# A change to a kernel

A Trainium2 kernel in raw Bass. Each change is traced through the code before it is run; then its result is given, and at the end why.

## The inputs

From the reference program:

~~~python
kernel_name = 'mk_seq_postln_d1_jaxref_r8_890d24'
_drawn_inputs = setup_inputs
def setup_inputs(seed: int=0):
    np.random.seed(seed)
    _w = jnp.asarray
    def _L0_attn_setup():
        import jax, jax.numpy as jnp
        import numpy as np
        B, S, HID = (2, 256, 256)
        NH, D_NOPE, D_ROPE, D_Q, D_V, LORA = (16, 128, 64, 192, 128, 64)
        SCALE = D_Q ** (-0.5)
        EPS = 1e-06
        def _rms_norm(x, weight, eps=EPS):
            xf = x.astype(jnp.float32)
            var = jnp.mean(xf * xf, axis=-1, keepdims=True)
            return (weight * (xf * jax.lax.rsqrt(var + eps))).astype(x.dtype)
        def _rotate_half(x):
            half = x.shape[-1] // 2
            return jnp.concatenate([-x[..., half:], x[..., :half]], axis=-1)
        key = jax.random.key(seed)
        ks = jax.random.split(key, 5)
        return {'hidden_states': jax.random.normal(ks[0], (B, S, HID), dtype=jnp.float32), 'Wq': jax.random.normal(ks[1], (NH * D_Q, HID), dtype=jnp.float32) * 0.02, 'Wkva': jax.random.normal(ks[2], (LORA + D_ROPE, HID), dtype=jnp.float32) * 0.02, 'kv_a_norm_weight': jnp.ones((LORA,), dtype=jnp.float32), 'Wkvb': jax.random.normal(ks[3], (NH * (D_NOPE + D_V), LORA), dtype=jnp.float32) * 0.02, 'Wo': jax.random.normal(ks[4], (HID, NH * D_V), dtype=jnp.float32) * 0.02, 'cos': jnp.ones((1, D_ROPE), dtype=jnp.float32), 'sin': jnp.zeros((1, D_ROPE), dtype=jnp.float32)}
    _L0_attn_in = _L0_attn_setup()
    def _L0_ffn_setup():
        import jax, jax.numpy as jnp
        import numpy as np
        DIM_IN = 256
        DIM_HIDDEN = 1024
        key = jax.random.key(seed)
        k_x, k_g, k_u, k_d = jax.random.split(key, 4)
        s_in = 1.0 / np.sqrt(DIM_IN)
        s_hid = 1.0 / np.sqrt(DIM_HIDDEN)
        x = jax.random.normal(k_x, (4, 256, DIM_IN), dtype=jnp.float32)
        w_gate = jax.random.uniform(k_g, (DIM_HIDDEN, DIM_IN), jnp.float32, -s_in, s_in)
        w_up = jax.random.uniform(k_u, (DIM_HIDDEN, DIM_IN), jnp.float32, -s_in, s_in)
        w_down = jax.random.uniform(k_d, (DIM_IN, DIM_HIDDEN), jnp.float32, -s_hid, s_hid)
        return {'x': x, 'w_gate': w_gate, 'w_up': w_up, 'w_down': w_down}
    _L0_ffn_in = _L0_ffn_setup()
    _d = {'L0_attn_hidden_states': _L0_attn_in['hidden_states'], 'L0_attn_Wq': _L0_attn_in['Wq'], 'L0_attn_Wkva': _L0_attn_in['Wkva'], 'L0_attn_kv_a_norm_weight': _L0_attn_in['kv_a_norm_weight'], 'L0_attn_Wkvb': _L0_attn_in['Wkvb'], 'L0_attn_Wo': _L0_attn_in['Wo'], 'L0_attn_cos': _L0_attn_in['cos'], 'L0_attn_sin': _L0_attn_in['sin'], 'L0_ffn_w_gate': _L0_ffn_in['w_gate'], 'L0_ffn_w_up': _L0_ffn_in['w_up'], 'L0_ffn_w_down': _L0_ffn_in['w_down']}
    _x0 = _d['L0_attn_hidden_states']
    _d['L0_attn_hidden_states'] = jax.random.normal(jax.random.fold_in(jax.random.key(seed), 1), (8, 256, 256), dtype=_x0.dtype)
    del _x0
    return _d
def setup_inputs(seed=0):
    import zlib
    import numpy as np
    out = dict(_drawn_inputs(seed))
    spreads = {'L0_attn_kv_a_norm_weight': (1.0, 0.6),
     'L0_attn_cos': (1.0, 0.6),
     'L0_attn_sin': (0.0, 0.8)}
    factors = {'L0_attn_Wq': 8.0}
    for name, (base, spread) in spreads.items():
        noise = np.random.default_rng([zlib.crc32(name.encode()), seed]).standard_normal(out[name].shape)
        drawn = base * np.exp(spread * noise) if base else spread * noise
        out[name] = jnp.asarray(drawn.astype(out[name].dtype))
    for name, factor in factors.items():
        out[name] = (out[name] * factor).astype(out[name].dtype)
    return out
~~~

## The kernel

This version passes the check below. Parts that the changes do not touch are left out, as marked.

~~~python
from contextlib import ExitStack
import concourse.bass as bass
from concourse import mybir
from concourse.alu_op_type import AluOpType as ALU
F32 = mybir.dt.float32
F32R = mybir.dt.float32r
ACT = mybir.ActivationFunctionType
P = 128
NB, S, HID = 8, 256, 256
NH, NOPE, ROPE, DV, LORA = 16, 128, 64, 128, 64
DQ = NOPE + ROPE
FF = 1024
NT = S // P
NC = HID // P
NP = NH // 2
# ... lines 16 to 19 left out
MASKED = -3.0e38
TOP = 3.4e38
SLOTS = 6
SLOT = 896
# ... lines 24 to 66 stand in the diff
            return ctx.enter_context(nc.sbuf_tensor(name, shape, dt))
        def pb(name, shape):
            return ctx.enter_context(nc.psum_tensor(name, shape, F32))
        def sem(name):
# ... lines 71 to 78 stand in the diff
        normw = sb("normw", [P, LORA])
        mhalf = sb("mhalf", [P, 2])
        stage = sb("stage", [P, SLOTS, SLOT])
        wkva_raw = sb("wkva_raw", [P, HID])
# ... lines 83 to 85 left out
        wot = sb("wot", [P, 2, HID])
        b_hi = sb("b_hi", [P, NP, HID], F32R)
        b_lo = sb("b_lo", [P, NP, HID], F32R)
        ff_hi = [sb(f"{n}_hi", [P, NC, FF], F32R) for n in ("gate", "up")] + [sb("down_hi", [P, NJ, HID], F32R)]
        ff_lo = [sb(f"{n}_lo", [P, NC, FF], F32R) for n in ("gate", "up")] + [sb("down_lo", [P, NJ, HID], F32R)]
        x_in = sb("x_in", [P, NT, HID])
        x_res = sb("x_res", [P, NT, HID])
        xt = sb("xt", [P, NC, S])
        xt_hi = sb("xt_hi", [P, NC, S], F32R)
        xt_lo = sb("xt_lo", [P, NC, S], F32R)
        ckv = sb("ckv", [P, NT, P])
        squares = sb("squares", [P, NT, LORA])
        ssq = sb("ssq", [P, NT])
        msq = sb("msq", [P, NT])
        rms = sb("rms", [P, NT])
# ... lines 101 to 103 left out
        c_parts = sb("c_parts", [P, NT, 2, LORA], F32R)
# ... lines 105 to 115 left out
        ot_hi = sb("ot_hi", [P, NP, S], F32R)
        ot_lo = sb("ot_lo", [P, NP, S], F32R)
        res = sb("res", [P, NT, HID])
        stats = sb("stats", [P, NT, 6])
# ... lines 120 to 122 left out
        x1 = sb("x1", [P, NT, HID])
# ... lines 124 to 135 left out
        x_in_loaded, x_res_loaded, small_loaded = sem("x_in_loaded"), sem("x_res_loaded"), sem("small_loaded")
        wkva_loaded = sem("wkva_loaded")
# ... lines 138 to 140 left out
        rope_chain, rope_ready = sem("rope_chain"), sem("rope_ready")
# ... lines 142 to 148 left out
        o_done, o_low_ready, o_sum_ready, ot_hi_ready, ot_ready = (
            sem("o_done"), sem("o_low_ready"), sem("o_sum_ready"), sem("ot_hi_ready"), sem("ot_ready"))
# ... lines 151 to 154 left out
        out_half, x1_ready, y_ready, y_free = sem("out_half"), sem("x1_ready"), sem("y_ready"), sem("y_free")
# ... lines 156 to 158 left out
        def plan():
# ... lines 160 to 162 left out
            def add(part, events, slope):
                for kind, arg, k in events:
                    if k is None:
                        continue
                    before = [(e, now[k, e]) for e in ("act", "dve")
                              if last_use[k] and e in READERS[last_use[k]]]
                    now["full", k] += 1
                    for e in READERS[kind]:
                        now[k, e] += 1
                    last_use[k] = kind
# ... lines 173 to 179 stand in the diff
            for key, use in uses.items():
                if key[0] == "middle":
                    use[4].update(growth)
            for i in now:
                now[i] = start[i] + growth[i] * (NB - 2)
            add("last", in_order(LAST), lambda i: 0)
            add("epilogue", EPILOGUE, lambda i: 0)
            return uses
        uses = plan()
        class Use:
            def __init__(self, part, kind, arg, b):
                self.bank, self.before, self.filled, self.after, self.growth = uses[part, kind, arg]
                self.b = b
                self.ps = bank[self.bank]
            def value(self, count, i):
                grow = self.growth[i]
                return self.b * grow + (count - grow) if grow else count
            def wait_free(self, pe):
                for e, count in self.before:
                    pe.wait_ge(read[self.bank, e], self.value(count, (self.bank, e)))
            def wait_full(self, eng):
                eng.wait_ge(full[self.bank], self.value(self.filled, ("full", self.bank)))
            def wait_read(self, eng, e):
                eng.wait_ge(read[self.bank, e], self.value(self.after[e], (self.bank, e)))
            @property
            def is_full(self):
                return full[self.bank]
            def read_by(self, e):
                return read[self.bank, e]
        def done(b, s, more=0):
            return b * NP + (s + 1 + more)
# ... lines 211 to 213 left out
        def after(b, s, n):
            return (b, s + n) if s + n < NP else (b + 1, s + n - NP)
        def run(eng, prologue, step, epilogue):
# ... lines 217 to 231 stand in the diff
        def follows(b, s, n):
            return not (isinstance(b, int) and b * NP + s + n >= NB * NP)
        a_of = {n: i for i, n in enumerate(LOADS)}
        def slot_of(kind, arg):
            return stage[:, a_of[kind, arg] % SLOTS, :], slot_loaded[a_of[kind, arg] % SLOTS]
        N_DMAS = {"A": 4, "B": 2, "F": 1}
        def slot_count(kind, arg):
            n = a_of[kind, arg]
            return 16 * sum(N_DMAS[k] for k, _ in LOADS[n % SLOTS:n + 1:SLOTS])
        block = ctx.enter_context(nc.Block())
        @block.sync
        def _(sp):
            def load_x(b):
                sp.dma_start(x_in[:, :, :], x[b].rearrange("(t p) c -> p t c", p=P)).then_inc(x_in_loaded, 16)
            def load_res(b):
                sp.dma_start(x_res[:, :, :], x[b].rearrange("(t p) c -> p t c", p=P)).then_inc(x_res_loaded, 16)
            def store_y(b):
                sp.wait_ge(y_ready, b + 1)
                sp.dma_start(out[b].rearrange("(t p) c -> p t c", p=P), y[:, :, :]).then_inc(y_free, 16)
            def load_weights(n):
                kind, i = LOADS[n]
                to, loaded = slot_of(kind, i)
                if n >= SLOTS:
                    k, j = LOADS[n - SLOTS]
                    part = "prologue" if ("prologue", k, j) in uses else "first"
                    Use(part, k, j, 0).wait_full(sp)
                if kind == "A":
                    heads = wq.rearrange("(h r) c -> r h c", r=DQ)[:, 2 * i:2 * i + 2, :]
                    kv = wkvb.rearrange("(h r) c -> r h c", r=NOPE + DV)[0:NOPE, 2 * i:2 * i + 2, :]
                    sp.dma_start(to[:, 0:512].rearrange("p (h c) -> p h c", h=2), heads[0:NOPE]).then_inc(loaded, 16)
                    sp.dma_start(to[:, 512:640].rearrange("p (h c) -> p h c", h=2), kv).then_inc(loaded, 16)
                    for h in range(2):
                        sp.dma_start(to[h * ROPE:(h + 1) * ROPE, 640:896], heads[NOPE:DQ, h, :]).then_inc(loaded, 16)
                elif kind == "B":
                    kv = wkvb.rearrange("(h r) c -> r h c", r=NOPE + DV)[NOPE:NOPE + DV, 2 * i:2 * i + 2, :]
                    cols = wo[:, 2 * i * DV:2 * (i + 1) * DV].rearrange("(o p) c -> p o c", p=P)
                    sp.dma_start(to[:, 0:512].rearrange("p (o c) -> p o c", o=2), cols).then_inc(loaded, 16)
                    sp.dma_start(to[:, 512:640].rearrange("p (h c) -> p h c", h=2), kv).then_inc(loaded, 16)
                else:
                    which, jj = divmod(i, 4)
                    if which < 2:
                        w = (w_gate, w_up)[which].rearrange("(j p) c -> p j c", p=P)[:, 2 * jj:2 * jj + 2, :]
# ... lines 274 to 279 stand in the diff
                    Use("prologue", "XT", 0, 0).wait_full(sp)
                    load_x(1)
                if n == 5:
                    load_res(0)
            Use("first", "XT", 1, 0).wait_full(sp)
            load_x(2)
            with sp.Fori(1, NB - 2) as b:
                Use("middle", "OUT", 1, b).wait_read(sp, "dve")
                load_res(b)
                Use("middle", "XT", 1, b).wait_full(sp)
                load_x(b + 2)
                store_y(b - 1)
            Use("middle", "OUT", 1, NB - 2).wait_read(sp, "dve")
            load_res(NB - 2)
            store_y(NB - 3)
            Use("last", "OUT", 1, NB - 1).wait_read(sp, "dve")
            load_res(NB - 1)
            store_y(NB - 2)
            store_y(NB - 1)
            sp.wait_ge(y_free, 16 * (NB + 1))
        @block.tensor
        def _(pe):
            def three(ps, w_hi, w_lo, m_hi, m_lo, start, stop):
                nc.tensor.matmul(ps, w_hi, m_hi, start=start, stop=False)
                nc.tensor.matmul(ps, w_hi, m_lo, start=False, stop=False)
                return nc.tensor.matmul(ps, w_lo, m_hi, start=False, stop=stop)
            def transposes(b, s):
                for h in range(2):
                    pe.wait_ge(prob_ready[h], done(b, s))
# ... lines 309 to 312 left out
            def queries(b, s):
# ... lines 314 to 316 left out
                if isinstance(b, int) and b == 0:
                    part = "prologue" if s < 3 else "first"
                    Use(part, "A", s, 0).wait_read(pe, "dve")
                for h in range(2):
                    n = 2 * s + h
                    for c in range(NC):
                        last = three(q_ps[:, h, :], a_hi[:, c, n, :], a_lo[:, c, n, :], xt_hi[:, c, :],
                                     xt_lo[:, c, :], c == 0, c == NC - 1)
                last.then_inc(q_done, 1)
            def scores(b, s):
                pe.wait_ge(q_lo_ready, done(b, s))
                i = s % 2
                for h in range(2):
                    nc.tensor.matmul(s_ps[h][:, 0:P], q0[:, i, h, :], kt[:, :], start=True, stop=True)
                    three(s_ps[h][:, P:3 * P], q1_hi[:, i, h, :], q1_lo[:, i, h, :], kt_hi[:, :], kt_lo[:, :],
                          True, True).then_inc(s_done[h], 1)
            def values(b, s):
                for h in range(2):
                    pe.wait_ge(pt_lo_ready[h], done(b, s))
                if s == 0:
                    pe.wait_ge(c_parts_ready, b + 1)
                if not (isinstance(b, int) and b == 0 and s == 0):
                    pe.wait_ge(o_sum_ready, done(b, s, -1))
                for k in range(NT):
                    cols = slice(0, S) if k == 0 else slice(S, S + P)
                    for pt in (pt_hi, pt_lo):
# ... lines 343 to 361 stand in the diff
                    if t == 0:
                        pe.wait_ge(h_ready, (b - 1) * NJ + (j + 1))
                    last = three(ps[:, 0:HID], h_hi[:, j, cols], h_lo[:, j, cols], ff_hi[2][:, j, :],
# ... lines 365 to 380 stand in the diff
                    use.wait_free(pe)
                    down(b, use.ps, arg, range(AHEAD[part]))
# ... lines 383 to 389 stand in the diff
                    pe.wait_ge(x_in_loaded, (nb + 1) * 16)
                    if part == "prologue":
                        pe.wait_ge(ident_ready, 1)
                    for c in range(NC):
                        for t in range(NT):
                            last = nc.tensor.transpose(ps[:, c * S + t * P:c * S + (t + 1) * P],
                                                       x_in[:, t, c * P:(c + 1) * P], ident[:, :])
                elif kind == "WKVA":
                    pe.wait_ge(wkva_loaded, 16)
                    pe.wait_ge(rope_ready, 2)
                    for c in range(NC):
# ... lines 401 to 406 stand in the diff
                        for c in range(NC):
                            last = nc.tensor.matmul(ps[:, t * P:(t + 1) * P], xt[:, c, t * P:(t + 1) * P],
                                                    wkvat[:, c, :], start=(c == 0), stop=(c == NC - 1))
                elif kind == "KT":
                    pe.wait_ge(c_ready, b + arg + 1)
                    for t in range(NT):
                        last = nc.tensor.transpose(ps[:, t * P:(t + 1) * P], ckv[:, t, :], ident[:, :])
                elif kind == "A":
                    w, loaded = slot_of("A", arg)
                    pe.wait_ge(loaded, slot_count("A", arg))
                    for c in range(NC):
                        for h in range(2):
                            nc.tensor.matmul(ps[:, c * S + h * LORA:c * S + h * LORA + P],
                                             w[:, h * HID + c * P:h * HID + (c + 1) * P],
                                             w[:, 512 + h * LORA:512 + h * LORA + P], start=True, stop=True)
                        last = nc.tensor.matmul(ps[:, c * S + P:(c + 1) * S], w[:, 640 + c * P:640 + (c + 1) * P],
                                                ropet[:, :, :], start=True, stop=True)
                elif kind == "WOT":
                    w, loaded = slot_of("B", arg)
                    pe.wait_ge(loaded, slot_count("B", arg))
                    for h in range(2):
                        for o in range(NC):
                            last = nc.tensor.transpose(ps[:, h * HID + o * P:h * HID + (o + 1) * P],
                                                       w[:, o * 256 + h * P:o * 256 + (h + 1) * P], ident[:, :])
                elif kind == "B":
                    w, _ = slot_of("B", arg)
                    for h in range(2):
                        last = nc.tensor.matmul(ps[:, h * HID:(h + 1) * HID], w[:, 512:640], wot[:, h, :],
                                                start=True, stop=True)
                elif kind == "F":
                    w, loaded = slot_of("F", arg)
                    pe.wait_ge(loaded, slot_count("F", arg))
                    for j in range(2):
                        for c in range(2):
                            at = c * 256 + j * P if arg < 8 else j * 256 + c * P
                            src = j * 256 + c * P if arg < 8 else c * 256 + j * P
                            last = nc.tensor.transpose(ps[:, at:at + P], w[:, src:src + P], ident[:, :])
                elif kind == "X1T":
                    pe.wait_ge(x1_ready, b)
                    for c in range(NC):
                        for t in range(NT):
                            last = nc.tensor.transpose(ps[:, c * S + t * P:c * S + (t + 1) * P],
                                                       x1[:, t, c * P:(c + 1) * P], ident[:, :])
                elif kind == "GU":
                    if arg == 0:
                        Use(part, "X1T", 0, b).wait_read(pe, "dve")
                    cols = slice(arg * P, (arg + 1) * P)
                    for g in range(2):
# ... lines 455 to 465 stand in the diff
                event("A", 2, "prologue", 0)
# ... lines 467 to 472 stand in the diff
                    if s == NP - 1:
                        Use(part, "KT", 1, b).wait_read(pe, "dve")
                    scores(*after(b, s, 1))
                if follows(b, s, 2):
                    queries(*after(b, s, 2))
                for e in ahead:
                    event(*e)
                values(b, s)
                for e in with_last(behind, leave):
                    event(*e)
            def epilogue(events):
                for e in events:
                    event(*e)
            run(pe, prologue, step, epilogue)
        @block.scalar
        def _(act):
            def copy(to, of):
                return nc.scalar.activation(to, of, ACT.Copy)
            def pt_high(b, s, h):
                act.wait_ge(t_done[h], done(b, s))
                copy(pt_hi[:, h, :], t_ps[h][:, 0:3 * P]).then_inc(pt_hi_ready[h], 1)
            def q_parts(b, s):
                act.wait_ge(q_done, done(b, s))
                copy(q0[:, s % 2, :, :], q_ps[:, :, 0:P])
                copy(q1_hi[:, s % 2, :, :], q_ps[:, :, P:S]).then_inc(q_act_ready, 1)
            def exps(b, s, h):
                act.wait_ge(max_ready[h], done(b, s))
# ... lines 500 to 504 left out
            def o_low_half(b, s):
                act.wait_ge(o_done, done(b, s))
                copy(o_low[:, :, :], o_ps[LORA:P, :, :]).then_inc(o_low_ready, 1)
            def event(kind, arg, part, b):
                if kind == "XSPLIT":
                    if part != "prologue":
                        act.wait_ge(q_done, done(b, NP - 1))
# ... lines 512 to 515 left out
                use = Use(part, kind, arg, b)
                ps = use.ps
                use.wait_full(act)
                if kind == "XT":
                    last = copy(xt[:, :, :], ps[:, :])
                elif kind == "CKV":
                    copy(ckv[:, :, :], ps[:, 0:NT * P]).then_inc(use.read_by("act"), 1)
                    use.wait_read(act, "act")
# ... lines 524 to 528 left out
                elif kind == "KT":
                    copy(kt[:, :], ps[:, 0:P])
                    last = copy(kt_hi[:, :], ps[:, 0:S])
                elif kind == "A":
# ... lines 533 to 535 left out
                elif kind == "WOT":
                    last = copy(wot[:, :, :], ps[:, :])
                elif kind == "B":
                    for h in range(2):
                        rows = slice(h * LORA, (h + 1) * LORA)
                        last = copy(b_hi[rows, arg, :], ps[rows, h * HID:(h + 1) * HID])
                elif kind == "F":
# ... lines 543 to 548 left out
                elif kind == "X1T":
                    last = copy(x1t_hi[:, :, :], ps[:, :])
                elif kind == "GU":
                    if arg >= 2:
                        Use(part, "GU", arg - 2, b).wait_read(act, "dve")
# ... lines 554 to 570 stand in the diff
                event("A", 2, "prologue", 0)
# ... lines 572 to 577 stand in the diff
                if follows(b, s, 1):
                    for h in range(2):
                        exps(*after(b, s, 1), h)
                if follows(b, s, 2):
                    q_parts(*after(b, s, 2))
                for e in ahead:
                    event(*e)
                o_low_half(b, s)
                for e in with_last(behind, leave):
                    event(*e)
            def epilogue(events):
                for e in events:
                    event(*e)
            run(act, prologue, step, epilogue)
        @block.vector
        def _(dve):
            tt, stt = nc.vector.tensor_tensor, nc.vector.scalar_tensor_tensor
            def low(to, of, high):
                return tt(to, of, high.bitcast(F32), ALU.subtract)
            def pt_low(b, s, h):
                dve.wait_ge(pt_hi_ready[h], done(b, s))
                low(pt_lo[:, h, :], t_ps[h][:, 0:3 * P], pt_hi[:, h, :]).then_inc(pt_lo_ready[h], 1)
            def maxima(b, s, h):
                hold(dve, s_done[h], done(b, s), dve_passed)
                for t, cols in ((0, slice(0, P)), (1, slice(P, 3 * P))):
                    last = nc.vector.tensor_tensor_reduce(
                        out=prob[:, h, cols], in0=s_ps[h][:, cols], in1=mask[:, (1 - t) * P:2 * P], scale=-SCALE,
                        scalar=TOP, op0=ALU.add, op1=ALU.min, accum_out=nmax[:, h, t:t + 1])
                last.then_inc(max_ready[h], 1)
            def row_reciprocals(b, s, h):
                dve.wait_ge(exp_ready[h], done(b, s))
                nc.vector.reciprocal(rrow[:, h, :], rowsum[:, h, :]).then_inc(rrow_ready[h], 1)
            def q_low(b, s):
                dve.wait_ge(q_act_ready, done(b, s))
                low(q1_lo[:, s % 2, :, :], q_ps[:, :, P:S], q1_hi[:, s % 2, :, :]).then_inc(q_lo_ready, 1)
            def o_add(b, s):
                dve.wait_ge(o_low_ready, done(b, s))
                if not (isinstance(b, int) and b == 0 and s == 0):
                    dve.wait_ge(ot_ready, done(b, s, -1))
# ... lines 617 to 628 stand in the diff
                    last = nc.vector.bn_aggr(moments[:, t, :], stats[:, t, :])
                last.then_inc(ln_chain, 1)
                dve.wait_ge(ln_chain, n * 2 + 2)
                nc.vector.tensor_scalar(vareps[:, :], moments[:, :, 1], LN_EPS, None, ALU.add).then_inc(vareps_ready, 1)
            def ln_scale(n, to, ready):
                dve.wait_ge(rstd_ready, n + 1)
                for t in range(NT):
                    last = nc.vector.tensor_scalar(to[:, t, :], res[:, t, :], moments[:, t, 0:1], rstd[:, t:t + 1],
                                                   ALU.subtract, ALU.mult)
                last.then_inc(ready, 1)
            def ln2_scale(f):
                dve.wait_ge(y_free, f * 16 + 16)
                ln_scale(f * 2 + 1, y, y_ready)
            def event(kind, arg, part, b):
                if kind == "XSPLIT":
                    dve.wait_ge(xt_hi_ready, b + arg + 1)
                    low(xt_lo[:, :, :], xt[:, :, :], xt_hi[:, :, :]).then_inc(xt_lo_ready, 1)
                elif kind == "CNORM":
                    dve.wait_ge(rms_ready, b + arg + 1)
                    for t in range(NT):
                        last = stt(ckv[:, t, 0:LORA], ckv[:, t, 0:LORA], rms[:, t:t + 1], normw[:, :], ALU.mult,
                                   ALU.mult)
                    last.then_inc(c_ready, 1)
                elif kind == "CKV":
# ... lines 653 to 666 stand in the diff
                ps = use.ps
                if kind == "WKVA":
                    use.wait_full(dve)
                    last = nc.vector.tensor_copy(wkvat[:, :, :], ps[:, 0:NC * P])
                else:
                    use.wait_read(dve, "act")
                if kind == "KT":
                    last = low(kt_lo[:, :], ps[:, 0:S], kt_hi[:, :])
                elif kind == "A":
# ... lines 676 to 679 left out
                elif kind == "B":
                    for h in range(2):
                        rows = slice(h * LORA, (h + 1) * LORA)
                        last = low(b_lo[rows, arg, :], ps[rows, h * HID:(h + 1) * HID], b_hi[rows, arg, :])
                elif kind == "F":
                    which, jj = divmod(arg, 4)
                    if which < 2:
                        cols = slice(jj * 256, (jj + 1) * 256)
                        last = low(ff_lo[which][:, :, cols], ps[:, :].rearrange("p (c j) -> p c j", c=2),
                                   ff_hi[which][:, :, cols])
# ... lines 690 to 692 left out
                elif kind == "X1T":
                    last = low(x1t_lo[:, :, :], ps[:, :].rearrange("p (c s) -> p c s", c=NC), x1t_hi[:, :, :])
                elif kind == "GU":
                    i = arg % 2
                    stt(act_g[:, i, :], act_g[:, i, :], 1.0, ps[:, 0:S], ALU.add, ALU.mult).then_inc(gated, 1)
                    dve.wait_ge(gated, (b - 1) * NJ + (arg + 1))
                    if arg >= 2:
                        dve.wait_ge(h_ready, (b - 1) * NJ + (arg - 1))
# ... lines 701 to 719 stand in the diff
                event("A", 2, "prologue", 0)
                dve.wait_ge(mask_ready, 1)
                for h in range(2):
                    maxima(0, 0, h)
# ... lines 724 to 729 stand in the diff
                if follows(b, s, 1):
                    for h in range(2):
                        maxima(*after(b, s, 1), h)
                if left:
                    event(*left)
                if s == 0 and not isinstance(b, int):
                    ln2_scale(b - 2)
                if s == 2 and part != "first":
                    ln_scale((b - 1) * 2, x1, x1_ready)
# ... lines 739 to 743 left out
                for e in ahead:
                    event(*e)
                o_add(b, s)
                for e in behind:
                    event(*e)
            def epilogue(events):
# ... lines 750 to 756 stand in the diff
        @block.gpsimd
        def _(pool):
            def keep(to, of):
                return nc.gpsimd.tensor_scalar(to, of, 1.0, 1.0, ALU.mult, ALU.mult)
            def normalise(b, s, h):
                hold(pool, rrow_ready[h], done(b, s), pool_passed)
                for t, cols in ((0, slice(0, P)), (1, slice(P, 3 * P))):
                    last = nc.gpsimd.tensor_scalar(prob[:, h, cols], prob[:, h, cols], rrow[:, h, t:t + 1], 1.0,
                                                   ALU.mult, ALU.mult)
                last.then_inc(prob_ready[h], 1)
            def o_split(b, s):
                pool.wait_ge(o_sum_ready, done(b, s))
                if not (isinstance(b, int) and b == 0):
                    if s == 0:
                        pool.wait_ge(out_half, b)
                    if s == NP // 2:
                        Use("middle", "OUT", 1, b).wait_full(pool)
                pool.sem_inc(pool_passed, 1)
                keep(ot_hi[:, s, :], o_sum[:, :]).then_inc(ot_hi_ready, 1)
                pool.wait_ge(ot_hi_ready, done(b, s))
                nc.gpsimd.tensor_tensor(ot_lo[:, s, :], o_sum[:, :], ot_hi[:, s, :].bitcast(F32), ALU.subtract)\
                    .then_inc(ot_ready, 1)
            def c_split(nb):
                pool.wait_ge(c_ready, nb + 1)
                if not isinstance(nb, int) or nb > 0:
                    pool.wait_ge(o_done, nb * NP)
# ... lines 783 to 785 left out
                nc.gpsimd.tensor_tensor(c_parts[:, :, 1, :], ckv[:, :, 0:LORA], c_parts[:, :, 0, :].bitcast(F32),
                                        ALU.subtract).then_inc(c_parts_ready, 1)
            def event(kind, arg, part, b):
# ... lines 789 to 796 stand in the diff
                    Use(part, kind, arg, b).wait_read(pool, "dve")
                    pool.sem_inc(pool_passed, 1)
                    keep(h_hi[:, arg, :], h_sum[:, arg % 2, :]).then_inc(h_hi_ready, 1)
                    pool.wait_ge(h_hi_ready, (b - 1) * NJ + (arg + 1))
                    nc.gpsimd.tensor_tensor(h_lo[:, arg, :], h_sum[:, arg % 2, :], h_hi[:, arg, :].bitcast(F32),
                                            ALU.subtract).then_inc(h_ready, 1)
            def prologue():
                nc.gpsimd.memset(ident[:, :], 0.0).then_inc(zeroed, 1)
                nc.gpsimd.memset(rot[:, :, :], 0.0).then_inc(zeroed, 1)
# ... lines 806 to 809 left out
                nc.gpsimd.affine_select(out=ident[:, :], in_=ident[:, :], compare_op=ALU.not_equal, fill=1.0, base=0,
                                        pattern=[[-1, P]], channel_multiplier=1).then_inc(ident_ready, 1)
                half = ROPE // 2
                for k, (sign, base) in enumerate(((-1.0, -half), (1.0, 0))):
                    v = rot[:, :, k * half:(k + 1) * half]
                    nc.gpsimd.affine_select(out=v, in_=v, compare_op=ALU.not_equal, fill=sign, base=base,
                                            pattern=[[-ROPE, 2], [-1, half]], channel_multiplier=1)\
# ... lines 817 to 819 left out
                event("CKV", 0, "prologue", 0)
# ... lines 821 to 836 left out
            def epilogue(events):
# ... lines 838 to 856 left out
~~~

## The check

Each version is built for the chip and then run in the instruction-level simulator with its race detector on. The run must end, and the outputs must be finite and agree with the reference within bounds. A version can fail by a data race, a semaphore race, a deadlock, NaN or inf, wrong values, a read of memory that it has not written, or a refusal by the build. The simulator fills memory that was never written with NaN and refuses most reads of bytes that still belong to an earlier tile.

## Change 1, to the kernel above

~~~diff
--- before.py
+++ after.py
@@ -24,43 +24,46 @@
 READERS = {"WKVA": ("dve",), "XT": ("act",), "CKV": ("act",), "A": ("act", "dve"), "KT": ("act", "dve"),
            "WOT": ("act",), "B": ("act", "dve"), "F": ("act", "dve"), "OUT": ("dve",), "X1T": ("act", "dve"),
            "GU": ("act", "dve"), "DN": ("dve",)}
-PROLOGUE = [("XT", 0, "Y"), ("WKVA", 0, "G"), ("A", 0, "Y"), ("CKV", 0, "G"), ("A", 1, "Y"), ("KT", 0, "G"),
-            ("A", 2, "Y")]
+PROLOGUE = [("XT", 0, "Y"), ("WKVA", 0, "G"), ("CKV", 0, "Y"), ("A", 0, "G"), ("A", 1, "Y"), ("KT", 0, "G"),
+            ("A", 2, "Y"), ("F", 0, "G"), ("F", 1, "Y")]
 FIRST = [
-    ([("WOT", 0, "G"), ("A", 3, "Y")], [("F", 0, "G"), ("B", 0, "Y")]),
-    ([("WOT", 1, "G"), ("A", 4, "Y")], [("F", 1, "G"), ("B", 1, "Y")]),
-    ([("WOT", 2, "G"), ("A", 5, "Y")], [("XT", 1, "G"), ("B", 2, "Y"), ("F", 2, "G")]),
-    ([("WOT", 3, "Y"), ("A", 6, "G")], [("CKV", 1, "Y"), ("B", 3, "G"), ("F", 3, "Y")]),
-    ([("WOT", 4, "G"), ("A", 7, "Y")], [("CNORM", 1, None), ("F", 4, "G"), ("B", 4, "Y"), ("F", 5, "G")]),
-    ([("WOT", 5, "Y"), ("F", 6, "G")], [("XSPLIT", 1, None), ("B", 5, "Y"), ("F", 7, "G")]),
-    ([("WOT", 6, "Y"), ("KT", 1, "G")], [("B", 6, "Y"), ("F", 8, "G"), ("F", 9, "Y")]),
-    ([("WOT", 7, "G"), ("F", 10, "Y")], [("B", 7, "G"), ("F", 11, "Y")]),
+    ([("WOT", 0, "G"), ("A", 3, "Y")], [("B", 0, "G")]),
+    ([("WOT", 1, "Y"), ("A", 4, "G")], [("B", 1, "Y")]),
+    ([("WOT", 2, "G"), ("A", 5, "Y")], [("B", 2, "G"), ("XT", 1, "Y")]),
+    ([("WOT", 3, "G"), ("A", 6, "Y")], [("B", 3, "G"), ("CKV", 1, "Y")]),
+    ([("WOT", 4, "G"), ("A", 7, "Y")], [("CNORM", 1, None), ("B", 4, "G"), ("F", 2, "Y")]),
+    ([("WOT", 5, "G"), ("F", 3, "Y")], [("XSPLIT", 1, None), ("B", 5, "G"), ("F", 4, "Y")]),
+    ([("WOT", 6, "G"), ("KT", 1, "Y")], [("B", 6, "G"), ("F", 5, "Y"), ("F", 6, "G")]),
+    ([("WOT", 7, "Y"), ("F", 7, "G")], [("B", 7, "Y"), ("F", 8, "G"), ("F", 9, "Y")]),
 ]
+REST = [("F", 10, "G"), ("F", 11, "Y")]
 MIDDLE = [
-    ([], [("OUTA", 0, None)]),
-    ([("OUTB", 0, None), ("OUT", 0, "G"), ("OUT", 1, "Y")], [("LN1SUM", 0, None)]),
-    ([("XT", 1, "Y")], [("X1T", 0, "G"), ("CKV", 1, "Y")]),
-    ([("GU", 0, "G")], [("CNORM", 1, None), ("GU", 1, "Y"), ("GU", 2, "G")]),
-    ([("GU", 3, "Y")], [("GU", 4, "G"), ("GU", 5, "Y")]),
-    ([("GU", 6, "G")], [("XSPLIT", 1, None), ("GU", 7, "Y")]),
-    ([("KT", 1, "G")], [("DN", 0, "Y")]),
-    ([("DN", 1, "G")], [("LN2SUM", 0, None)]),
+    ([("OUTA", 0, None)], [("OUT", 0, "G")]),
+    ([("OUT", 1, "Y")], [("XT", 1, "G")]),
+    ([("CKV", 1, "Y")], [("X1T", 0, "G")]),
+    ([("GU", 0, "Y")], [("CNORM", 1, None), ("GU", 1, "G"), ("GU", 2, "Y")]),
+    ([("GU", 3, "G")], [("GU", 4, "Y"), ("GU", 5, "G")]),
+    ([("GU", 6, "Y"), ("GU", 7, "G")], [("XSPLIT", 1, None)]),
+    ([("KT", 1, "Y")], [("DN", 0, "G")]),
+    ([("DN", 1, "Y")], []),
 ]
 OF_NEXT = ("XT", "CKV", "CNORM", "XSPLIT", "KT")
 def in_last(s, ahead, behind):
     if s == NP - 2:
         ahead, behind = ahead + behind, []
+    if s >= NP - 2:
+        ahead = [(kind, arg, {"G": "Y", "Y": "G"}[k]) for kind, arg, k in ahead]
     return tuple([e for e in events if e[0] not in OF_NEXT] for events in (ahead, behind))
 LAST = [in_last(s, *events) for s, events in enumerate(MIDDLE)]
-EPILOGUE = [("OUTA", 0, None), ("OUTB", 0, None), ("OUT", 0, "S"), ("OUT", 1, "R"), ("LN1SUM", 0, None),
+EPILOGUE = [("OUTA", 0, None), ("OUT", 0, "S"), ("OUT", 1, "R"),
             ("X1T", 0, "G"), ("GU", 0, "Y"), ("GU", 1, "S"), ("GU", 2, "R"), ("GU", 3, "G"), ("GU", 4, "Y"),
             ("GU", 5, "S"), ("GU", 6, "R"), ("GU", 7, "G"), ("DNA", 0, None), ("DNA", 1, None), ("DN", 0, "Y"),
-            ("DN", 1, "S"), ("LN2SUM", 0, None)]
+            ("DN", 1, "S")]
 AHEAD = {"middle": 0, "last": 0, "epilogue": NJ - 1}
 def in_order(steps):
     return [e for ahead, behind in steps for e in ahead + behind]
-DEFERRED = ("A", "WOT", "B", "F", "GU")
-LOADS = [e[:2] for e in PROLOGUE + in_order(FIRST) if e[0] in "ABF"]
+DEFERRED = ("A", "WOT", "B", "F", "GU", "OUT", "DN")
+LOADS = [e[:2] for e in PROLOGUE + in_order(FIRST) + REST if e[0] in "ABF"]
 def layer(nc, x, wq, wkva, norm_w, wkvb, wo, cos, sin, w_gate, w_up, w_down, out):
     with ExitStack() as ctx:
         def sb(name, shape, dt=F32):
@@ -71,8 +74,8 @@
             return ctx.enter_context(nc.semaphore(name))
         ident = sb("ident", [P, P])
         mask = sb("mask", [P, 2 * P])
-        cosb = sb("cosb", [P, 2, ROPE])
-        sinb = sb("sinb", [P, 2, ROPE])
+        cosb = sb("cosb", [P, ROPE])
+        sinb = sb("sinb", [P, ROPE])
         rot = sb("rot", [P, 2, ROPE])
         ropet = sb("ropet", [P, 2, ROPE])
         kfold = sb("kfold", [P, 2, ROPE])
@@ -173,7 +176,7 @@
                     uses[part, kind, arg] = (k, before, now["full", k], {e: now[k, e] for e in READERS[kind]},
                                              {i: slope(i) for i in now})
             add("prologue", PROLOGUE, lambda i: 0)
-            add("first", in_order(FIRST), lambda i: 0)
+            add("first", in_order(FIRST) + REST, lambda i: 0)
             start = dict(now)
             add("middle", in_order(MIDDLE), lambda i: 0)
             growth = {i: now[i] - start[i] for i in now}
@@ -217,15 +220,22 @@
             def steps(of, left=None):
                 for b, s, events, part in of:
                     ahead, behind = ([(kind, arg, part, b) for kind, arg, _ in some] for some in events)
+                    if part == "middle" and isinstance(b, int):
+                        ahead = [(kind, arg, "first", b) for kind, arg, _ in REST] + ahead
                     leave = behind.pop() if behind and behind[-1][0] in DEFERRED else None
                     step(b, s, ahead, behind, leave, left, part)
                     left = leave
-                assert left is None
+                return left
+            def left_by_step_0(b):
+                kind, arg, _ = MIDDLE[0][1][-1]
+                return kind, arg, "middle", b
             prologue()
             steps([(0, s, FIRST[s], "first") for s in range(NP)] + [(1, 0, MIDDLE[0], "middle")])
             with eng.Fori(1, NB - 1) as b:
-                steps([(b, s, MIDDLE[s], "middle") for s in range(1, NP)] + [(b + 1, 0, MIDDLE[0], "middle")])
-            steps([(NB - 1, s, LAST[s], "last") for s in range(1, NP)])
+                steps([(b, s, MIDDLE[s], "middle") for s in range(1, NP)] + [(b + 1, 0, MIDDLE[0], "middle")],
+                      left_by_step_0(b))
+            left = steps([(NB - 1, s, LAST[s], "last") for s in range(1, NP)], left_by_step_0(NB - 1))
+            assert left is None
             epilogue([(kind, arg, "epilogue", NB) for kind, arg, _ in EPILOGUE])
         def with_last(behind, leave):
             return behind + [leave] * bool(leave)
@@ -274,6 +284,8 @@
                     else:
                         w = w_down[:, 2 * jj * P:2 * (jj + 1) * P].rearrange("(o p) c -> p o c", p=P)
                     sp.dma_start(to[:, 0:512].rearrange("p (j c) -> p j c", j=2), w).then_inc(loaded, 16)
+            load_x(0)
+            sp.dma_start(wkva_raw[:, :], wkva).then_inc(wkva_loaded, 16)
             for n in range(len(LOADS)):
                 load_weights(n)
                 if n == 1:
@@ -343,19 +355,14 @@
                         last = nc.tensor.matmul(o_ps[:, :, k * P:S], c_parts[:, k, :, :], pt[:, :, cols],
                                                 start=(k == 0 and pt is pt_hi), stop=(k == 1 and pt is pt_lo))
                 last.then_inc(o_done, 1)
-            def project(b, part, pairs):
-                for t in range(NT):
-                    use = Use(part, "OUT", t, b)
-                    for p in pairs:
-                        if t == 0 and p >= NP // 2:
-                            pe.wait_ge(ot_ready, done(b - 1, p))
-                        cols = slice(t * P, (t + 1) * P)
-                        last = three(use.ps[:, 0:HID], ot_hi[:, p, cols], ot_lo[:, p, cols], b_hi[:, p, :],
-                                     b_lo[:, p, :], p == 0, p == NP - 1)
-                    if pairs[-1] == NP - 1:
-                        last.then_inc(use.is_full, 1)
-                    elif t == 1:
-                        last.then_inc(out_half, 1)
+            def project(b, ps, t, pairs):
+                cols = slice(t * P, (t + 1) * P)
+                for p in pairs:
+                    if t == 0 and p >= NP // 2:
+                        pe.wait_ge(ot_ready, done(b - 1, p))
+                    last = three(ps[:, 0:HID], ot_hi[:, p, cols], ot_lo[:, p, cols], b_hi[:, p, :],
+                                 b_lo[:, p, :], p == 0, p == NP - 1)
+                return last
             def down(b, ps, t, chunks):
                 cols = slice(t * P, (t + 1) * P)
                 for j in chunks:
@@ -365,16 +372,15 @@
                                  ff_lo[2][:, j, :], j == 0, j == NJ - 1)
                 return last
             def event(kind, arg, part, b):
-                if kind in ("CNORM", "XSPLIT", "LN1SUM", "LN2SUM", "OUT"):
+                if kind in ("CNORM", "XSPLIT"):
                     return
                 if kind == "OUTA":
                     for t in range(2):
                         Use(part, "OUT", t, b).wait_free(pe)
                     pe.wait_ge(ot_ready, done(b - 1, NP // 2 - 1))
-                    project(b, part, range(0, NP // 2))
-                    return
-                if kind == "OUTB":
-                    project(b, part, range(NP // 2, NP))
+                    for t in range(2):
+                        last = project(b, Use(part, "OUT", t, b).ps, t, range(NP // 2))
+                    last.then_inc(out_half, 1)
                     return
                 if kind == "DNA":
                     use = Use(part, "DN", arg, b)
@@ -383,7 +389,7 @@
                     return
                 use = Use(part, kind, arg, b)
                 ps = use.ps
-                if kind != "DN" or AHEAD[part] == 0:
+                if kind != "OUT" and (kind != "DN" or AHEAD[part] == 0):
                     use.wait_free(pe)
                 if kind == "XT":
                     nb = b + arg
@@ -401,6 +407,7 @@
                         last = nc.tensor.matmul(ps[:, c * P:(c + 1) * P], wkva_raw[:, c * P:(c + 1) * P],
                                                 kfold[:, :, :], start=True, stop=True)
                 elif kind == "CKV":
+                    Use(part, "XT", arg, b).wait_read(pe, "act")
                     if part == "prologue":
                         Use(part, "WKVA", 0, 0).wait_read(pe, "dve")
                     for t in range(NT):
@@ -455,11 +462,13 @@
                         for c in range(NC):
                             last = three(ps[:, g * S:(g + 1) * S], ff_hi[g][:, c, cols], ff_lo[g][:, c, cols],
                                          x1t_hi[:, c, :], x1t_lo[:, c, :], c == 0, c == NC - 1)
+                elif kind == "OUT":
+                    last = project(b, ps, arg, range(NP // 2, NP))
                 elif kind == "DN":
                     last = down(b, ps, arg, range(AHEAD[part], NJ))
                 last.then_inc(use.is_full, 1)
             def prologue():
-                for kind, arg in (("XT", 0), ("WKVA", 0), ("A", 0), ("CKV", 0), ("A", 1)):
+                for kind, arg in (("XT", 0), ("WKVA", 0), ("CKV", 0), ("A", 0), ("A", 1)):
                     event(kind, arg, "prologue", 0)
                 queries(0, 0)
                 event("KT", 0, "prologue", 0)
@@ -467,6 +476,8 @@
                 Use("prologue", "KT", 0, 0).wait_read(pe, "dve")
                 scores(0, 0)
                 queries(0, 1)
+                for j in range(2):
+                    event("F", j, "prologue", 0)
             def step(b, s, ahead, behind, leave, left, part):
                 transposes(b, s)
                 if follows(b, s, 1):
@@ -554,17 +565,14 @@
                     last = nc.scalar.activation(act_g[:, arg % 2, :], ps[:, 0:S], ACT.Tanh, scale=0.5)
                 last.then_inc(use.read_by("act"), 1)
             def prologue():
-                act.dma_start(x_in[:, :, :], x[0].rearrange("(t p) c -> p t c", p=P)).then_inc(x_in_loaded, 16)
                 for to, of in ((cosb, cos), (sinb, sin)):
-                    for k in range(2):
-                        act.dma_start(to[:, k, :], of.partition_broadcast(P)).then_inc(small_loaded, 16)
-                act.dma_start(wkva_raw[:, :], wkva).then_inc(wkva_loaded, 16)
+                    act.dma_start(to[:, :], of.partition_broadcast(P)).then_inc(small_loaded, 16)
                 act.dma_start(normw[:, :], norm_w.rearrange("(a n) -> a n", a=1).partition_broadcast(P))\
                    .then_inc(small_loaded, 16)
                 event("XT", 0, "prologue", 0)
                 Use("prologue", "XT", 0, 0).wait_read(act, "act")
                 event("XSPLIT", 0, "prologue", 0)
-                for kind, arg in (("A", 0), ("CKV", 0), ("A", 1)):
+                for kind, arg in (("CKV", 0), ("A", 0), ("A", 1)):
                     event(kind, arg, "prologue", 0)
                 q_parts(0, 0)
                 event("KT", 0, "prologue", 0)
@@ -572,6 +580,8 @@
                 for h in range(2):
                     exps(0, 0, h)
                 q_parts(0, 1)
+                for j in range(2):
+                    event("F", j, "prologue", 0)
             def step(b, s, ahead, behind, leave, left, part):
                 for h in range(2):
                     pt_high(b, s, h)
@@ -617,12 +627,13 @@
                 for h in range(2):
                     last = tt(o_sum[h * LORA:(h + 1) * LORA, :], o_ps[0:LORA, h, :], o_low[:, h, :], ALU.add)
                 last.then_inc(o_sum_ready, 1)
-            def ln_sum(n, residual, banks):
-                for t, use in enumerate(banks):
-                    use.wait_full(dve)
-                    tt(res[:, t, :], use.ps[:, 0:HID], residual[:, t, :], ALU.add).then_inc(use.read_by("dve"), 1)
-                    use.wait_read(dve, "dve")
-                    last = nc.vector.bn_stats(stats[:, t, :], res[:, t, :])
+            def ln_sum(n, residual, t, use):
+                use.wait_full(dve)
+                tt(res[:, t, :], use.ps[:, 0:HID], residual[:, t, :], ALU.add).then_inc(use.read_by("dve"), 1)
+                use.wait_read(dve, "dve")
+                last = nc.vector.bn_stats(stats[:, t, :], res[:, t, :])
+                if t < NT - 1:
+                    return
                 last.then_inc(ln_chain, 1)
                 hold(dve, ln_chain, n * 2 + 1, dve_passed)
                 for t in range(NT):
@@ -653,14 +664,16 @@
                     dve.wait_ge(ssq_ready, b + arg + 1)
                     nc.vector.tensor_scalar(msq[:, :], ssq[:, :], 1.0 / LORA, RMS_EPS, ALU.mult, ALU.add)\
                       .then_inc(msq_ready, 1)
-                elif kind == "LN1SUM":
-                    dve.wait_ge(x_res_loaded, b * 16)
-                    if part == "epilogue":
-                        dve.wait_ge(y_ready, NB - 1)
-                    ln_sum((b - 1) * 2, x_res, [Use(part, "OUT", t, b) for t in range(NT)])
-                elif kind == "LN2SUM":
-                    dve.wait_ge(x1_ready, b)
-                    ln_sum((b - 1) * 2 + 1, x1, [Use(part, "DN", t, b) for t in range(NT)])
+                elif kind == "OUT":
+                    if arg == 0:
+                        dve.wait_ge(x_res_loaded, b * 16)
+                        if part == "epilogue":
+                            dve.wait_ge(y_ready, NB - 1)
+                    ln_sum((b - 1) * 2, x_res, arg, Use(part, kind, arg, b))
+                elif kind == "DN":
+                    if arg == 0:
+                        dve.wait_ge(x1_ready, b)
+                    ln_sum((b - 1) * 2 + 1, x1, arg, Use(part, kind, arg, b))
                 if kind not in ("WKVA", "A", "KT", "B", "F", "X1T", "GU"):
                     return
                 use = Use(part, kind, arg, b)
@@ -701,19 +714,20 @@
                     last = stt(h_sum[:, i, :], act_g[:, i, :], 0.5, ps[:, S:2 * S], ALU.mult, ALU.mult)
                 last.then_inc(use.read_by("dve"), 1)
             def prologue():
-                dve.wait_ge(small_loaded, 16 * 5)
+                dve.wait_ge(small_loaded, 16 * 3)
                 dve.wait_ge(ident_ready, 1)
                 dve.wait_ge(rot_ready, 2)
-                tt(rot[:, :, :], rot[:, :, :], sinb[:, :, :], ALU.mult).then_inc(rope_chain, 1)
-                tt(cosb[:, :, :], cosb[:, :, :], ident[:, :].rearrange("p (k d) -> p k d", k=2), ALU.mult)\
-                    .then_inc(rope_chain, 1)
-                dve.wait_ge(rope_chain, 2)
-                tt(ropet[:, :, :], rot[:, :, :], cosb[:, :, :], ALU.add).then_inc(rope_ready, 1)
+                for k in range(2):
+                    tt(rot[:, k, :], rot[:, k, :], sinb[:, :], ALU.mult)
+                    last = tt(ropet[:, k, :], cosb[:, :], ident[:, k * ROPE:(k + 1) * ROPE], ALU.mult)
+                last.then_inc(rope_chain, 1)
+                dve.wait_ge(rope_chain, 1)
+                tt(ropet[:, :, :], ropet[:, :, :], rot[:, :, :], ALU.add).then_inc(rope_ready, 1)
                 nc.vector.tensor_copy(kfold[:, 0, :], ident[:, 0:LORA])
                 dve.wait_ge(rope_ready, 1)
                 nc.vector.tensor_copy(kfold[:, 1, :], ropet[:, 1, :]).then_inc(rope_ready, 1)
                 event("WKVA", 0, "prologue", 0)
-                for kind, arg in (("XSPLIT", 0), ("A", 0), ("CKV", 0), ("CNORM", 0), ("A", 1)):
+                for kind, arg in (("XSPLIT", 0), ("CKV", 0), ("A", 0), ("CNORM", 0), ("A", 1)):
                     event(kind, arg, "prologue", 0)
                 q_low(0, 0)
                 event("KT", 0, "prologue", 0)
@@ -724,6 +738,8 @@
                 for h in range(2):
                     row_reciprocals(0, 0, h)
                 q_low(0, 1)
+                for j in range(2):
+                    event("F", j, "prologue", 0)
             def step(b, s, ahead, behind, leave, left, part):
                 for h in range(2):
                     pt_low(b, s, h)
@@ -750,7 +766,7 @@
                 ln2_scale(NB - 2)
                 for e in events:
                     event(*e)
-                    if e[0] == "LN1SUM":
+                    if e[:2] == ("OUT", NT - 1):
                         ln_scale((NB - 1) * 2, x1, x1_ready)
                 ln2_scale(NB - 1)
             run(dve, prologue, step, epilogue)
@@ -789,8 +805,8 @@
                 if kind == "CKV":
                     pool.wait_ge(msq_ready, b + arg + 1)
                     nc.gpsimd.tensor_tensor(rms[:, :], msq[:, :], mhalf[:, :], ALU.pow).then_inc(rms_ready, 1)
-                elif kind in ("LN1SUM", "LN2SUM"):
-                    n = (b - 1) * 2 + (kind == "LN2SUM")
+                elif kind in ("OUT", "DN") and arg == NT - 1:
+                    n = (b - 1) * 2 + (kind == "DN")
                     pool.wait_ge(vareps_ready, n + 1)
                     nc.gpsimd.tensor_tensor(rstd[:, :], vareps[:, :], mhalf[:, :], ALU.pow).then_inc(rstd_ready, 1)
                 elif kind == "GU":
~~~

### Trace

1. The hunks in order.
- Tables: PROLOGUE, FIRST, MIDDLE and EPILOGUE get new orders and banks (G, Y). REST holds F10 and F11. OUTB, LN1SUM and LN2SUM vanish. `in_last` swaps banks for s >= 6. DEFERRED gains OUT and DN. LOADS is reordered.
- `cosb` and `sinb` shrink to [P, ROPE].
- `plan` adds REST to part "first".
- `run` prepends REST at step (1, 0), returns `left`, and feeds `left_by_step_0` onwards.
- sync issues `load_x(0)` and the wkva load, before the weights.
- tensor: `project` works per t; OUTA and OUT are separate; CKV waits for XT; the prologue runs CKV before A0 and ends with F0, F1.
- scalar: DMAs drop from six to three; the prologue order changes.
- vector: `ln_sum` works per t under events OUT and DN; the rope chain is rewritten; the prologue order changes; the epilogue test changes.
- gpsimd: rstd is computed at OUT/DN with arg 1.

2. Is the bank sequence consistent? The prologue gives XT Y, WKVA G, CKV Y, A0 G, A1 Y, KT G, A2 Y, F0 G, F1 Y, which is also the tensor issue order. FIRST step 0 is WOT0 G, A3 Y, B0 G. Step 7 is WOT7 Y, F7 G, B7 Y, F8 G, F9 Y; REST is F10 G, F11 Y. MIDDLE starts OUT0 G, OUT1 Y and alternates to KT Y, DN0 G, DN1 Y: 16 uses, eight per bank. At b=1 OUT0 waits for act and dve of F10. Later `value` gives `b * grow + (count - grow)`, all reads up to the previous DN0, so one stored list serves every trip.

3. Can B read `wot` before the scalar copy lands? B has no explicit wait on WOT. In every step WOTs and Bs share a bank (G,G; Y,Y; G,G for steps 2 to 6; Y,Y in step 7), so `use.wait_free(pe)` of B includes an act count past WOT's read. The next WOT's copy waits for a fill issued after B's matmuls on the in-order tensor queue.

4. Weight slots: LOADS is A0 A1 A2 F0 F1 A3 B0 A4 B1 A5 B2 A6 B3 A7 B4 F2 F3 B5 F4 B6 F5 F6 F7 B7 F8 F9 F10 F11. Load n waits for the full of n-6: B0 on A0, A5 on F0 (prologue), B2 on F1, A6 on A3, B3 on B0, F2 on A5, B7 (23) on B5, F9 on B6, F11 (27) on F6. Could a consumer need a load whose gate lies later on the tensor queue? WOT7 needs load 23; its gate is in step 5, and load 22 gates on F3. F10 in step (1,0) gates on F5 of step 6. No cycle. `slot_count` follows the same list.

5. x loads: `load_x(0)` gives 16, and XT0 waits 16. After n == 1 the sync engine waits for XT0 full and issues `load_x(1)`. XT1 waits 32. The middle XT at b=1 needs 48, from `load_x(2)` after load 27, whose gate is in step 6. In the loop sync waits OUT1 read, then XT full, which is tensor's order in step 1. The last trip b=5 loads x[7].

6. Rope: `small_loaded` gets cos, sin and norm, 48, equal to `16 * 3`. `rot[:, k]` is multiplied by sin, `ropet[:, k]` is cos times the k-th half of `ident`, and the sum follows a wait on `rope_chain` 1 from the last of four vector instructions. Every byte of `ropet` is written before the in-place add. `rope_ready` still reaches 2.

7. CKV now sits in Y. In the middle the previous Y use is OUT1, whose readers do not cover `xt`. The added `Use(part, "XT", arg, b).wait_read(pe, "act")` closes that read; ("first","XT",1), ("middle","XT",1) and ("prologue","XT",0) all exist. The overwrite of `ckv` in step 2 follows values(b,0), which waited for `c_parts_ready` b + 1, so the gpsimd read has ended.

8. OUTA in step 0, ahead: it waits both banks free and `ot_ready` for pair 3, opens accumulation in G and Y with `p == 0`, and increments `out_half` once after t = 1. OUT0 follows in the same step and OUT1 in step 1. Does anything use G or Y in between? In step 0 only values intervenes, in `o_ps`. XT G comes after OUT1 and waits for the vector read of OUT0. Each bank holds one open group. OUT0 waits for `ot_ready` of pairs 4 to 7 and OUT1 follows in order. `o_split` at s = 0 waits `out_half` b, and at s = 4 waits OUT1 full, so no operand is overwritten early. At (1,0), F10 and F11 precede OUTA; vector handles left F9, then F10 and F11, before `o_add`, so the free waits are met.

9. Deferred work on vector: OUT0 is left from step 0 and done in step 1, before OUT1 in ahead. The first `steps` call drops its returned OUT0, and `left_by_step_0(b)` hands it to trip b. For b=7 the third call does the same. DN0 is left from step 6 to 7 and precedes DN1. In LAST, DN0 is moved into ahead and nothing is left, so `assert left is None` holds.

10. Layer norm: OUT0 writes `res[:, 0]` in step 1, after `ln2_scale(b - 2)` in step 0 on the same engine. `bn_stats` of t = 0 waits for its add through `wait_read(dve, "dve")`; the t = 1 stats instruction raises `ln_chain` after it. `ln_scale` at s = 2 needs rstd from OUT1 in step 1. DN1 in step 7 precedes `ln2_scale` in (b+1, 0). `x_res_loaded` 16b is met by `load_res(b-1)`, and the sync reload waits on OUT1's vector read.

11. GU6 and GU7 are both in ahead of step 5. Vector's GU7 waits `h_ready` for GU5, which was left from step 4. Vector does GU5 first. The gpsimd step body is left out: if it took its left event after `o_split`, a cycle would form, since `o_add(5)` comes after GU7. The printed lines do not show its order. The vector step takes left before ahead. Scalar's GU7 waits for vector's GU5, also free of a cycle.

12. LAST and epilogue: with KT dropped the sequence is GU7 G, DN0 Y, DN1 G by the swap. X1T G and GU0 Y then wait on dve reads. Sync waits on ("last","OUT",1). Epilogue OUTA takes S and R as before; values(7,7) has already waited on the probabilities derived from the scores. `e[:2] == ("OUT", NT - 1)` triggers `ln_scale` before X1T. `y_ready` 7 is raised by vector's own `ln2_scale(6)`.

13. Space shrinks. New operands are slices of legal SBUF tensors on the same engines.

14. Weighing: no printed line gives a fault. The riskiest new access is CKV reading `xt` away from XT's bank, closed by the XT `wait_read`; next is B reading `wot`, closed by the shared bank. The residual doubt is gpsimd's hidden step order in step 11. The forecast is a pass.

Verdict before the run: it passes the check (chance of passing: 85 in 100).

### Result

The version passed the check.

## Why change 1 passed

A near version failed with a data race:

~~~text
RaceCondition: Single-core race (core 0)
READ(xt) without proper synchronization with prior op WRITE(xt) which is Activation instruction #168, but this READ is only synchronized with Activation instructions through #166.
Prior Instruction I-2458 : ACT Activation wait:S[G_full]>=R[Activation_tmp_2455] out=[dt.float32@xt_set:[[512, 128], [1, 512]]] in=[dt.float32@g_ps_set:[[512, 128], [1, 512]], 0, 1, 0] func=ActivationFunctionType.Copy  update:S[G_read_by_act]++1
[cut]
~~~

From that version to this one:

~~~diff
--- before.py
+++ after.py
@@ -408,4 +408,5 @@
                                                 kfold[:, :, :], start=True, stop=True)
                 elif kind == "CKV":
+                    Use(part, "XT", arg, b).wait_read(pe, "act")
                     if part == "prologue":
                         Use(part, "WKVA", 0, 0).wait_read(pe, "dve")
~~~

`xt` is filled by the scalar copy of XT and read by the CKV matmuls on the tensor engine. The code's rule: `wait_free` of a use waits for the reads of its own bank, so it covers that copy if CKV, or a use before it on the tensor queue, reuses XT's bank.

Two places have that cover. In the new prologue XT and CKV both take Y. In `FIRST`, A6 in Y lies between XT1 in Y and CKV1.

The new `MIDDLE` has none. XT1 is in G, the very next use is `("CKV", 1, "Y")`, and the last use of Y is OUT1, read by the vector engine alone. The waits of step 2 that precede CKV on the tensor queue concern scalar work issued before the XT copy. The added line `Use(part, "XT", arg, b).wait_read(pe, "act")` names the missing read.

The near version lacks only that line. Its message blames a READ of `xt` against an Activation write that waits on `G_full` with a register value, so it is the loop's XT copy. The reader is not named; it is likely a CKV matmul. It was ordered only through Activation instruction #166, not #168.

The kernel before the change needed no such line: its `MIDDLE` had XT and CKV both in Y, its prologue put A0 in Y between them, and its `FIRST` put F2 in G after XT1 in G.

On a chip. No chip run of this version is shown, and a pass in the simulator leaves that open.

The trace in hindsight. The forecast was right. Step 7 decided it: it saw that OUT1, the previous Y user, does not cover `xt`, and closed the gap with the added wait, exactly where the near version races. Step 14 rightly ranked this access as the riskiest.

Step 1 is false in "DMAs drop from six to three": the old scalar prologue issued seven, namely `x_in`, four for cos and sin, `wkva_raw` and `normw`. Step 6 is not affected. Step 1 is also false in giving `EPILOGUE` a new order and new banks: it only loses OUTB, LN1SUM and LN2SUM, and what remains keeps its order and banks.

Recounted and correct are the 28 loads and their gates, the 16 middle uses and the 48 of `small_loaded`. Step 11 left open the gpsimd step order, whose lines are left out; the pass settles that no such cycle arises in the run.

To carry over. When a change reassigns rotating PSUM banks, look for each SBUF buffer that one engine copies out of a bank and another reads under a later use. If no intervening wait on the reader covers that copy, as a reuse of the producer's bank does here, a wait that covers it is needed, such as an explicit one on that copy.
